# A change to a kernel

A Trainium2 kernel in Tile for eight cores. Each change is traced through the code before it is run; then its result is given, and at the end why.

## The inputs

From the reference program:

~~~python
kernel_name = 'mk_xattn_seq_d1_seqx_r4_61881b'
~~~

The reference program's inputs, by name, type and shape, before any split over the cores:

~~~text
x: bfloat16 [8, 512, 320]
ctx_2048: bfloat16 [8, 1601, 512]
fside_Bx4x4_0: bfloat16 [8, 4, 4]
L0_xattn_w_q: bfloat16 [320, 320]
L0_xattn_w_k: bfloat16 [512, 320]
L0_xattn_w_v: bfloat16 [512, 320]
L0_xattn_w_k_ip: bfloat16 [512, 320]
L0_xattn_w_v_ip: bfloat16 [512, 320]
L0_xattn_w_out: bfloat16 [320, 320]
L0_xattn_b_out: bfloat16 [320]
~~~

## The kernel

This version passes the check below.

~~~python
import numpy as np
import ml_dtypes
import concourse.bass as bass
import concourse.tile as tile
from concourse import mybir
from concourse.libnrt import get_dma_mask_from_physical, logical_to_physical_core_id
from concourse.libnrt import PhysicalAddress
BF = mybir.dt.bfloat16
F32 = mybir.dt.float32
ALU = mybir.AluOpType
ACTF = mybir.ActivationFunctionType
AX = mybir.AxisListType
H, DH, D, C = 20, 16, 320, 512
NQ, NK, NIP = 512, 1593, 8
NT = 12
KPAD = 1664
SHIFT = -20.0
LOW, HIGH = 1e-25, 1e30
TRI = [128, 128, 64]
STAGES = [[2 * k, 2 * k + 1] for k in range(6)]
REST = 6
def input_shard_spec():
    ax = ("core_a", "core_b", "hbm")
    return {
        "x": (ax, None, None),
        "ctx_2048": (ax, None, None),
        "fside_Bx4x4_0": (ax, None, None),
    }
def _constants():
    p = np.arange(128)
    c = np.zeros((128, 32), np.float32)
    c[:, 0:2] = ((p[:, None] % 32) // 16 == np.arange(2)).astype(np.float32)
    c[:, 4:12] = (p[:, None] // 16 == np.arange(8)).astype(np.float32)
    c[:, 12] = p % 32
    c[:, 13:17] = p[:, None] // 32 + 4 * np.arange(4)
    c[:, 17] = (p < 57).astype(np.float32)
    c[:, 18] = ((p >= 64) & (p < 121)).astype(np.float32)
    return c
def kernel(tc, ins, outs):
    nc = tc.nc
    x, ctx, bbox = ins["x"], ins["ctx_2048"], ins["fside_Bx4x4_0"]
    wq, wk, wv = ins["L0_xattn_w_q"], ins["L0_xattn_w_k"], ins["L0_xattn_w_v"]
    wki, wvi = ins["L0_xattn_w_k_ip"], ins["L0_xattn_w_v_ip"]
    wo, bo = ins["L0_xattn_w_out"], ins["L0_xattn_b_out"]
    out = outs[0]
    V, S, P, T = nc.vector, nc.scalar, nc.gpsimd, nc.tensor
    table = nc.inline_tensor(_constants(), name="consts_tab")
    eye = nc.inline_tensor(np.eye(128, dtype=ml_dtypes.bfloat16), name="eye_tab")
    from contextlib import ExitStack
    with ExitStack() as st:
        pool = st.enter_context(tc.tile_pool(name="keep", bufs=1))
        wpool = st.enter_context(tc.tile_pool(name="work", bufs=2))
        pst = ExitStack()
        ppool = pst.enter_context(tc.tile_pool(name="probs", bufs=29))
        ps_s = st.enter_context(tc.psum_pool(name="ps_s", bufs=2))
        ps_p = st.enter_context(tc.psum_pool(name="ps_p", bufs=2))
        every = [pool.tile([128, 8, D], BF, name=f"every{q}") for q in range(4)]
        res = [pool.tile([128, D], BF, name=f"res{q}") for q in range(4)]
        cst = pool.tile([128, 32], F32, name="cst")
        ident = pool.tile([128, 128], BF, name="ident")
        xs = pool.tile([128, 4, D], BF, name="xs")
        cxg = [ppool.tile([128, 3, C], BF, name="cx", tag="pr") for _ in range(5)]
        cx = lambda t: cxg[t // 3][:, t % 3, :]
        zero = pool.tile([128, 512], BF, name="zero")
        wq_s = pool.tile([128, 3, 384], BF, name="wq_s")
        wk_s = pool.tile([128, 4, 384], BF, name="wk_s")
        wv_s = pool.tile([128, 4, D], BF, name="wv_s")
        wki_s = pool.tile([128, 4, D], BF, name="wki_s")
        wvi_s = pool.tile([128, 4, D], BF, name="wvi_s")
        wo_s = pool.tile([128, 3, D], BF, name="wo_s")
        wo_p = pool.tile([128, 3, D], BF, name="wo_p")
        bo_s = pool.tile([128, D], BF, name="bo_s")
        bb_s = pool.tile([128, 16], BF, name="bb_s")
        def ctx_load(eng, a, b):
            eng.dma_start(out=cxg[a // 3][:, a % 3:a % 3 + b - a, :], in_=ctx[0, a * 128:b * 128, :].rearrange("(t p) c -> p t c", p=128))
        nc.sync.dma_start(out=xs[:, 0, :], in_=x[0, 0:128, :])
        nc.scalar.dma_start(out=ident[:], in_=eye[:, :])
        ctx_load(nc.scalar, 0, 2)
        nc.gpsimd.dma_start(out=cst[:], in_=table[:, :])
        nc.sync.dma_start(out=wq_s[:, 0:2, 0:D], in_=wq[0:256, :].rearrange("(t p) d -> p t d", p=128))
        nc.scalar.dma_start(out=wk_s[:, :, 0:D], in_=wk[:, :].rearrange("(t p) d -> p t d", p=128))
        nc.sync.dma_start(out=wq_s[0:64, 2, 0:D], in_=wq[256:320, :])
        ctx_load(nc.sync, 2, 3)
        ctx_load(nc.sync, 3, 6)
        ctx_load(nc.sync, 6, 9)
        ctx_load(nc.sync, 9, 12)
        nc.sync.dma_start(out=cxg[4][0:65, 0, :], in_=ctx[0, 1536:1601, :])
        nc.sync.dma_start(out=xs[:, 1:4, :], in_=x[0, 128:512, :].rearrange("(t p) d -> p t d", p=128))
        nc.sync.dma_start(out=wv_s[:], in_=wv[:, :].rearrange("(t p) d -> p t d", p=128))
        nc.sync.dma_start(out=wki_s[:], in_=wki[:, :].rearrange("(t p) d -> p t d", p=128))
        nc.sync.dma_start(out=wvi_s[:], in_=wvi[:, :].rearrange("(t p) d -> p t d", p=128))
        nc.sync.dma_start(out=wo_s[:, 0:2, :], in_=wo[0:256, :].rearrange("(t p) d -> p t d", p=128))
        nc.sync.dma_start(out=wo_s[0:64, 2, :], in_=wo[256:320, :])
        xT = pool.tile([128, 3, NQ], BF, name="xT")
        QT = pool.tile([128, 3, NQ], BF, name="QT")
        QM = [pool.tile([128, 3, 2, 128], BF, name=f"QM{q}") for q in range(4)]
        cxT = pool.tile([128, 4, KPAD], BF, name="cxT")
        cipT = pool.tile([128, 4, NIP], BF, name="cipT")
        KT = pool.tile([128, 3, KPAD], BF, name="KT")
        KP = pool.tile([128, 3, 128], BF, name="KP")
        VA = pool.tile([128, 13, H, 32], BF, name="VA")
        xb = pool.tile([128, 4, D], F32, name="xb")
        on2 = [pool.tile([128, 3, 4, 32], BF, name=f"on{k}") for k in range(2)]
        warm = pool.tile([128, 1], F32, name="warm")
        V.memset(zero[:], 0.0)
        V.memset(warm[:], 0.0)
        every_out = out.rearrange("b (t p) d -> p t b d", p=128)
        with tc.manual_schedule(engines={mybir.EngineType.PE, mybir.EngineType.Activation, mybir.EngineType.DVE}):
            S.activation(out=warm[:], in_=warm[:], func=ACTF.Exp)
            P.tensor_copy(out=wq_s[:, 0:2, 320:384], in_=wq_s[:, 0:2, 256:320])
            P.tensor_copy(out=wq_s[0:64, 2, 320:384], in_=wq_s[0:64, 2, 256:320])
            P.tensor_copy(out=wk_s[:, :, 320:384], in_=wk_s[:, :, 256:320])
            P.memset(cxT[:, :, 1593:1600], 0.0)
            P.memset(cxT[:, :, 1657:1664], 0.0)
            P.memset(KP[:], 0.0)
            for t in range(13):
                P.memset(VA[:, t, :, :], 1.0)
            P.memset(wo_p[:], 0.0)
            wo_v = wo.rearrange("(u hh d) n -> u hh d n", u=5, hh=4)
            for hh in range(4):
                for k in range(2):
                    P.dma_start(out=wo_p[32 * hh + 16 * k:32 * hh + 16 * k + 16, 0:3 - k, :], in_=wo_v[k::2, hh].rearrange("u d n -> d u n"))
            for k in range(2):
                P.memset(on2[k][:], 0.0)
            P.dma_start(out=bo_s[:], in_=bo.rearrange("(o d) -> o d", o=1).broadcast_to([128, D]))
            P.dma_start(out=bb_s[:], in_=bbox[0].rearrange("(o m) c -> o (m c)", o=1).broadcast_to([128, 16]))
            wt = ps_s.tile([128, 3, 512], F32, name="wt", tag="sc")[:, 0, :]
            def heat(n):
                for _ in range(n):
                    T.matmul(wt, lhsT=zero[:, 0:128], rhs=zero[:], start=True, stop=True)
            def x_T(t, n):
                pt = ps_p.tile([128, 3, 2, 128], BF, name="pt", tag="pp")
                for k in range(n):
                    for c in range(3):
                        T.transpose(pt[0:TRI[c], c, k, :], xs[:, t + k, c * 128:c * 128 + TRI[c]], ident[:])
                w = n * 128
                V.tensor_copy(out=xT[:, 0:2, t * 128:t * 128 + w], in_=pt[:, 0:2, 0:n, :].rearrange("p c k q -> p c (k q)"))
                V.tensor_copy(out=xT[0:64, 2, t * 128:t * 128 + w], in_=pt[0:64, 2, 0:n, :].rearrange("p k q -> p (k q)"))
            def ctx_T(t, early=False):
                pt = ps_p.tile([128, 2, 4, 128], BF, name="pt", tag="pp")
                if t == NT:
                    for c in range(4):
                        T.transpose(pt[:, 0, c, 0:65], cx(t)[0:65, c * 128:(c + 1) * 128], ident[0:65, 0:65])
                    V.tensor_copy(out=cxT[:, :, 1536:1593], in_=pt[:, 0, :, 0:57])
                    V.tensor_copy(out=cxT[:, :, 1600:1657], in_=pt[:, 0, :, 0:57])
                    V.tensor_copy(out=cipT[:], in_=pt[:, 0, :, 57:65])
                    return
                for k in range(2):
                    if early:
                        heat(1)
                    if early and k:
                        pt = ps_p.tile([128, 2, 4, 128], BF, name="pt", tag="pp")
                    for c in range(4):
                        T.transpose(pt[:, k, c, :], cx(t + k)[:, c * 128:(c + 1) * 128], ident[:])
                    if early and k == 0:
                        S.activation(out=cxT[:, :, t * 128:(t + 1) * 128], in_=pt[:, 0], func=ACTF.Copy)
                    elif early:
                        V.tensor_copy(out=cxT[:, :, (t + 1) * 128:(t + 2) * 128], in_=pt[:, 1])
                if not early:
                    V.tensor_copy(out=cxT[:, :, t * 128:(t + 2) * 128].rearrange("p c (t k) -> p t c k", t=2), in_=pt[:])
            def q_proj(g, lo, hi):
                n = hi - lo
                pq = ps_p.tile([128, 512], F32, name="pq", tag="pp")
                for c in range(3):
                    T.matmul(pq[:, 0:n], lhsT=wq_s[0:TRI[c], c, g * 128:(g + 1) * 128], rhs=xT[0:TRI[c], c, lo:hi], start=c == 0, stop=c == 2)
                V.tensor_copy(out=QT[:, g, lo:hi], in_=pq[:, 0:n])
                if lo == 0:
                    masks(0, g)
            def masks(qb, g):
                for hb in range(2):
                    V.tensor_scalar(out=QM[qb][:, g, hb, :], in0=QT[:, g, qb * 128:(qb + 1) * 128],
                                    scalar1=cst[:, hb:hb + 1], scalar2=None, op0=ALU.mult)
            def k_proj(s, g):
                lo, n = s * 256, 256 if s < REST else 128
                pk = ps_p.tile([128, 512], F32, name="pk", tag="pp")
                for c in range(4):
                    T.matmul(pk[:, 0:n], lhsT=wk_s[:, c, g * 128:(g + 1) * 128], rhs=cxT[:, c, lo:lo + n], start=c == 0, stop=c == 3)
                V.tensor_copy(out=KT[:, g, lo:lo + n], in_=pk[:, 0:n])
                if s == REST:
                    for r in range(4):
                        V.tensor_copy(out=KP[32 * r:32 * r + 32, g, 64 * (r % 2):64 * (r % 2) + 64], in_=pk[32 * r:32 * r + 32, 0:64])
            def v_proj(t):
                pv = ps_p.tile([128, D], F32, name="pv", tag="pp")
                for c in range(4):
                    T.matmul(pv[:], lhsT=cxT[:, c, t * 128:(t + 1) * 128], rhs=wv_s[:, c, :], start=c == 0, stop=c == 3)
                V.tensor_copy(out=VA[:, t, :, 0:16], in_=pv[:].rearrange("p (h d) -> p h d", h=H))
                if t == NT:
                    va = VA[:, t, :, :].rearrange("p (u k b) d -> p u k b d", k=2, b=2)
                    for k in range(2):
                        V.tensor_scalar(out=va[:, :, k, :, :], in0=va[:, :, k, :, :],
                                        scalar1=cst[:, 17 + k:18 + k], scalar2=None, op0=ALU.mult)
            def bank_list(qb):
                r = []
                for s in range(6):
                    for g in range(2):
                        for k in range(4):
                            r.append((qb, [(g, k, 2 * s), (g, k, 2 * s + 1)]))
                    if s % 2:
                        for k in range(4):
                            t = 2 * s - 2 + 2 * (k // 2)
                            r.append((qb, [(2, k, t), (2, k, t + 1)]))
                r += [(qb, [(0, 0, NT), (1, 0, NT)]), (qb, [(0, 2, NT), (1, 2, NT)]), (qb, [(2, 0, NT), (2, 0, NT)])]
                return r
            banks = []
            for qb in range(4):
                banks += bank_list(qb)
            chunks = []
            k = 0
            while k < len(banks):
                n = 3
                chunks.append(list(range(k, min(k + n, len(banks)))))
                k += n
            where = {}
            def s_mm(ci, ch):
                n = len(ch)
                ps = ps_s.tile([128, 3, 2, 256], F32, name="sc", tag="sc")
                pr = ppool.tile([128, 3, 4, 128], BF, name="pr", tag="pr")
                for j in range(2):
                    for i, b in enumerate(ch):
                        qb, sl = banks[b]
                        g, r, t = sl[j]
                        if t == NT:
                            rows = slice(32 * r, 32 * r + 64)
                            lhsT = KP[rows, g, :]
                        else:
                            rows = slice(32 * r, 32 * r + 32)
                            lhsT = KT[rows, g, t * 128:(t + 1) * 128]
                        T.matmul(ps[:, i, j, :], lhsT=lhsT, rhs=QM[qb][rows, g, :, :].rearrange("p h q -> p (h q)"), start=True, stop=True,
                                 tile_position=(rows.start, 0))
                S.activation(out=pr[:, 0:n, :, :].rearrange("p n h q -> p n (h q)"), in_=ps[:, 0:n, :, :].rearrange("p n j q -> p n (j q)"),
                             func=ACTF.Exp, bias=SHIFT, scale=0.25)
                for i, b in enumerate(ch):
                    where[b] = (pr, i, ci)
            acc = {}
            seen = set()
            def av(bs):
                for j in range(2):
                    todo = []
                    for b in bs:
                        qb, sl = banks[b]
                        pr, i, _ = where[b]
                        g, r, t = sl[j]
                        if t == NT and g == 2 and j:
                            continue
                        for rr in ((r, r + 1) if t == NT else (r,)):
                            for hb in range(2):
                                todo.append((8 * g + 2 * (rr % 2 if g == 2 else rr) + hb, t, pr[:, i, 2 * j + hb, :]))
                    for h, t, rhs in todo:
                        u, hh = h // 4, h % 4
                        if (qb, u == 4) not in acc:
                            acc[qb, u == 4] = ps_p.tile([128, 1 if u == 4 else 4, 128], F32, name="acc", tag="pp")
                        a, col = acc[qb, u == 4], u % 4
                        key = (qb, u == 4, hh)
                        T.matmul(a[32 * hh:32 * hh + 32, col, :], lhsT=VA[:, t, h, :], rhs=rhs,
                                 start=key not in seen, stop=True, skip_group_check=True, tile_position=(0, 32 * hh))
                        seen.add(key)
            PI = pool.tile([128, 2, NQ], BF, name="PI")
            VWo = pool.tile([128, 2, D], BF, name="VWo")
            bdk = pool.tile([128, 3, 8, NIP], BF, name="bdk")
            bdv = pool.tile([128, 3, 8, NIP], BF, name="bdv")
            sip = pool.tile([128, 4, H, NIP], F32, name="sip")
            mx = pool.tile([128, 4, H], F32, name="mx")
            pn = pool.tile([128, 4, H, NIP], BF, name="pn")
            mk = pool.tile([128, 4, 8], F32, name="mk")
            def ip_kv(w, bd):
                if True:
                    pk = ps_p.tile([128, 3, NIP], F32, name="pki", tag="pp")
                    for g in range(3):
                        for c in range(4):
                            T.matmul(pk[0:TRI[g], g, :], lhsT=w[:, c, g * 128:g * 128 + TRI[g]], rhs=cipT[:, c, :],
                                     start=c == 0, stop=c == 3)
                    for g in range(3):
                        n = TRI[g]
                        V.tensor_tensor(out=bd[0:n, g, :, :], in0=pk[0:n, g, :].unsqueeze(1).broadcast_to([n, 8, NIP]),
                                        in1=cst[0:n, 4:12].unsqueeze(2).broadcast_to([n, 8, NIP]), op=ALU.mult)
            def ip_mask():
                bx = wpool.tile([128, 4, 4], F32, name="bx")
                V.tensor_copy(out=bx[:], in_=bb_s[:].rearrange("p (m c) -> p m c", m=4))
                V.tensor_scalar(out=bx[:, :, 0:3:2], in0=bx[:, :, 0:3:2], scalar1=31.0, scalar2=None, op0=ALU.mult)
                V.tensor_scalar(out=bx[:, :, 1:4:2], in0=bx[:, :, 1:4:2], scalar1=15.0, scalar2=None, op0=ALU.mult)
                inx = wpool.tile([128, 4], F32, name="inx")
                tmp = wpool.tile([128, 4], F32, name="tmp4")
                V.tensor_scalar(out=inx[:], in0=bx[:, :, 0], scalar1=cst[:, 12:13], scalar2=None, op0=ALU.is_le)
                V.tensor_scalar(out=tmp[:], in0=bx[:, :, 2], scalar1=cst[:, 12:13], scalar2=None, op0=ALU.is_ge)
                V.tensor_tensor(out=inx[:], in0=inx[:], in1=tmp[:], op=ALU.mult)
                iny = wpool.tile([128, 4, 4], F32, name="iny")
                tm2 = wpool.tile([128, 4, 4], F32, name="tm2")
                yb = cst[:, 13:17].unsqueeze(2).broadcast_to([128, 4, 4])
                V.tensor_tensor(out=iny[:], in0=yb, in1=bx[:, :, 1].unsqueeze(1).broadcast_to([128, 4, 4]), op=ALU.is_ge)
                V.tensor_tensor(out=tm2[:], in0=yb, in1=bx[:, :, 3].unsqueeze(1).broadcast_to([128, 4, 4]), op=ALU.is_le)
                V.tensor_tensor(out=iny[:], in0=iny[:], in1=tm2[:], op=ALU.mult)
                V.tensor_tensor(out=iny[:], in0=iny[:], in1=inx[:].unsqueeze(1).broadcast_to([128, 4, 4]), op=ALU.mult)
                anyb = wpool.tile([128, 4], F32, name="anyb")
                V.tensor_reduce(out=anyb[:], in_=iny[:], axis=AX.X, op=ALU.max)
                V.tensor_scalar(out=mk[:, :, 0:4], in0=anyb[:].unsqueeze(2).broadcast_to([128, 4, 4]), scalar1=-10000.0, scalar2=None, op0=ALU.mult)
                V.tensor_scalar(out=mk[:, :, 4:8], in0=iny[:], scalar1=10000.0, scalar2=-10000.0, op0=ALU.mult, op1=ALU.add)
            def ip_score(qb):
                pi = ps_p.tile([128, H, NIP], F32, name="pi", tag="pp")
                for g in range(3):
                    n = TRI[g]
                    T.matmul(pi[:, 8 * g:8 * g + n // 16, :].rearrange("p h j -> p (h j)"), lhsT=QT[0:n, g, qb * 128:(qb + 1) * 128],
                             rhs=bdk[0:n, g, 0:n // 16, :].rearrange("p h j -> p (h j)"), start=True, stop=True)
                V.scalar_tensor_tensor(out=sip[:, qb, :, :], in0=pi[:], scalar=0.25,
                                       in1=mk[:, qb, :].unsqueeze(1).broadcast_to([128, H, NIP]), op0=ALU.mult, op1=ALU.add)
            def ip_max():
                V.tensor_reduce(out=mx[:], in_=sip[:], axis=AX.X, op=ALU.max)
                V.tensor_tensor(out=sip[:], in0=sip[:], in1=mx[:].unsqueeze(3).broadcast_to([128, 4, H, NIP]), op=ALU.subtract)
            def ip_exp():
                S.activation(out=sip[:], in_=sip[:], func=ACTF.Exp)
            def ip_norm():
                V.tensor_reduce(out=mx[:], in_=sip[:], axis=AX.X, op=ALU.add)
                V.reciprocal(out=mx[:], in_=mx[:])
                V.tensor_tensor(out=pn[:], in0=sip[:], in1=mx[:].unsqueeze(3).broadcast_to([128, 4, H, NIP]), op=ALU.mult)
            def ip_T(c, n):
                pt = ps_p.tile([128, 512], BF, name="pt", tag="pp")
                for qb in range(4):
                    T.transpose(pt[0:n, qb * 128:(qb + 1) * 128],
                                pn[:, qb, 16 * c:16 * c + n // 8, :].rearrange("p h j -> p (h j)"), ident[:])
                V.tensor_copy(out=PI[0:n, c, :], in_=pt[0:n, :])
            def ip_vwo(g):
                n = TRI[g]
                o, m = ((0, 64), (64, 64), (0, 32))[g]
                pw = ps_p.tile([128, D], F32, name="pw", tag="pp")
                T.matmul(pw[o:o + m, :], lhsT=bdv[0:n, g, 0:n // 16, :].rearrange("p h j -> p (h j)"), rhs=wo_s[0:n, g, :], start=True, stop=True)
                V.tensor_copy(out=VWo[o:o + m, g // 2, :], in_=pw[o:o + m, :])
            def xb_add():
                for t in range(4):
                    P.tensor_tensor(out=xb[:, t, :], in0=xs[:, t, :], in1=bo_s[:], op=ALU.add)
            oTs = {}
            us = {}
            lall = pool.tile([128, 4, 20], F32, name="lall")
            fmine = pool.tile([1, 16], F32, name="fmine")
            fall = pool.tile([1, 8, 16], F32, name="fall")
            fbad = pool.tile([1, 1], mybir.dt.int32, name="fbad")
            ones = pool.tile([128, 1], BF, name="ones")
            P.memset(ones[:], 1.0)
            P.memset(fmine[:], 1.0)
            pos = {}
            def fin_a(qb, last):
                if qb not in us:
                    us[qb] = wpool.tile([128, 5, 4, 32], F32, name="u")
                u = us[qb]
                lo, hi = (4, 5) if last else (0, 4)
                V.transpose(u[:, lo:hi, :, :].rearrange("p u a d -> p (u a d)"), acc[qb, last][:].rearrange("p u q -> p (u q)"))
                V.tensor_copy(out=lall[:, qb, lo * 4:hi * 4], in_=u[:, lo:hi, :, 16])
                rl = wpool.tile([128, 5, 4, 1], F32, name="rl")
                V.reciprocal(out=rl[:, lo:hi], in_=u[:, lo:hi, :, 16:17])
                on = on2[qb % 2]
                for k in range(1 if last else 2):
                    V.tensor_tensor(out=on[:, lo // 2:(hi + 1) // 2, :, 16 * k:16 * k + 16], in0=u[:, lo + k:hi:2, :, 0:16],
                                    in1=rl[:, lo + k:hi:2].broadcast_to([128, (hi - lo + 1) // 2, 4, 16]), op=ALU.mult)
                if qb not in oTs:
                    oTs[qb] = wpool.tile([128, 3, 128], BF, name="oT")
                lo, hi = (2, 3) if last else (0, 2)
                V.transpose(oTs[qb][:, lo:hi, :].rearrange("p u q -> p (u q)"), on[:, lo:hi].rearrange("p u a d -> p (u a d)"))
            def fin_ip(qb):
                po = pos[qb] = ps_p.tile([128, D], F32, name="po", tag="pp")
                qs = slice(qb * 128, (qb + 1) * 128)
                T.matmul(po[:], lhsT=PI[:, 0, qs], rhs=VWo[:, 0, :], start=True, stop=False)
                T.matmul(po[:], lhsT=PI[0:32, 1, qs], rhs=VWo[0:32, 1, :], start=False, stop=False)
            def fin_b(qb):
                fin_ip(qb)
                oT, po = oTs[qb], pos[qb]
                for u in range(3):
                    T.matmul(po[:], lhsT=oT[:, u, :], rhs=wo_p[:, u, :], start=False, stop=u == 2)
                V.tensor_tensor(out=res[qb][:], in0=po[:], in1=xb[:, qb, :], op=ALU.add)
            def check():
                cl = wpool.tile([128, 80], F32, name="cl")
                lf = lall[:].rearrange("p a h -> p (a h)")
                V.tensor_scalar(out=cl[:], in0=lf, scalar1=LOW, scalar2=HIGH, op0=ALU.max, op1=ALU.min)
                V.tensor_tensor(out=cl[:], in0=cl[:], in1=lf, op=ALU.is_equal)
                ok = wpool.tile([128, 1], F32, name="ok")
                V.tensor_reduce(out=ok[:], in_=cl[:], axis=AX.X, op=ALU.min)
                okb = wpool.tile([128, 1], BF, name="okb")
                V.tensor_copy(out=okb[:], in_=ok[:])
                pc = ps_p.tile([1, 1], F32, name="pc", tag="pp")
                T.matmul(pc[:], lhsT=okb[:], rhs=ones[:], start=True, stop=True)
                V.tensor_scalar(out=fmine[:, 0:1], in0=pc[:], scalar1=127.5, scalar2=None, op0=ALU.is_ge)
            cst_ = ExitStack()
            cc = cst_.enter_context(tc.collective(replica_groups=[list(range(8))], shared_outs=[e[:] for e in every] + [fall[:]], sems=5))
            def send(qb):
                ev = every[qb]
                recv = cc.sems[qb]
                for arm in tc.SwitchCoreId([mybir.EngineType.Pool, mybir.EngineType.SP], n=128):
                    r = arm.logical % 8
                    dst = logical_to_physical_core_id(arm.logical - r, 0, trn_type="TRN2")
                    pa = PhysicalAddress.from_phys(dst, node_id=0)
                    if r:
                        mask = get_dma_mask_from_physical(int(arm) % 128, dst)
                        cc.remote_dma(ev[:, r, :], res[qb][:], remote_sem=recv, pid=pa.pnc, routing_id=pa.rid, dma_engine_mask=mask)
                    else:
                        if qb == 0:
                            cc.wait_entry_barrier(synchronizes=[])
                        nsem = sum(get_dma_mask_from_physical(logical_to_physical_core_id(arm.logical + k, 0, trn_type="TRN2"),
                                                              int(arm) % 128).bit_count() for k in range(1, 8))
                        nc.sync.dma_start(out=every_out[:, qb, 0, :], in_=res[qb][:])
                        cc.wait_inc(recv, nsem, acquire=[ev[:]])
                        nc.sync.dma_start(out=every_out[:, qb, 1:8, :], in_=ev[:, 1:8, :])
            fill = []
            def F(name, cost, fn, *a):
                fill.append((name, cost, fn, a))
            def VF(ts):
                for t in ts:
                    F(f"v{t}", 656, v_proj, t)
            def KF(*ks):
                for s, g in ks:
                    F(f"k{s}{g}", 264 if s == REST else 526, k_proj, s, g)
            def CF(*ts):
                for t in ts:
                    F(f"c{t}", 528 if t < NT else 264, ctx_T, t)
            KF((0, 1))
            CF(2)
            KF((1, 0), (1, 1))
            CF(4)
            F("q2", 200, q_proj, 2, 0, 128)
            KF((0, 2), (1, 2), (2, 0))
            CF(6)
            KF((2, 1), (3, 0))
            CF(8)
            KF((3, 1), (2, 2), (3, 2), (4, 0))
            CF(10)
            KF((4, 1), (5, 0))
            CF(12)
            KF((5, 1), (4, 2), (5, 2))
            F("x1", 400, x_T, 1, 2)
            KF((6, 0))
            F("x3", 200, x_T, 3, 1)
            KF((6, 1), (6, 2))
            for g in range(3):
                F(f"q{g}r", 590, q_proj, g, 128, 512)
            for g in range(3):
                F(f"m1{g}", 0, masks, 1, g)
            VF(range(6))
            F("ipm", 0, ip_mask)
            F("xb", 0, xb_add)
            VF(range(6, 13))
            F("ipk", 700, ip_kv, wki_s, bdk)
            F("ipv", 700, ip_kv, wvi_s, bdv)
            for qb in range(4):
                F(f"ips{qb}", 700, ip_score, qb)
            F("ipx", 0, ip_max)
            for qb in range(2, 4):
                for g in range(3):
                    F(f"m{qb}{g}", 0, masks, qb, g)
            fill = fill[::-1]
            done = set()
            def pop():
                name, cost, fn, a = fill.pop()
                fn(*a)
                done.add(name)
                return cost
            heat(5)
            x_T(0, 1)
            ctx_T(0, True)
            q_proj(0, 0, 128)
            k_proj(0, 0)
            q_proj(1, 0, 128)
            def needs(b):
                qb, sl = banks[b]
                r = set()
                for g, _, t in sl:
                    s = t // 2
                    if (s, g) != (0, 0):
                        r.add(f"k{s}{g}")
                    if qb:
                        r.add(f"m{qb}{g}")
                    elif g == 2:
                        r.add("q2")
                return r
            later = []
            groups = []
            for qb in range(4):
                own = [b for b in range(len(banks)) if banks[b][0] == qb]
                g2 = [b for b in own if banks[b][1][0][0] == 2]
                main = own if qb == 3 else [b for b in own if b not in g2]
                for lst, last in ((main, False), (g2, True)):
                    if last and qb == 3:
                        continue
                    part = [lst[k:k + 2] for k in range(0, len(lst), 2)]
                    for k, p in enumerate(part):
                        groups.append((p, qb, last, k == len(part) - 1))
            nch = len(chunks)
            LAG = 70
            ip_end = 0
            ngrp = 0
            cur = 0
            budget = 0
            out_done = set()
            used = 0
            def av_ok():
                if ngrp >= len(groups):
                    return False
                g, qb, _, _ = groups[ngrp]
                if qb == 3 and any(banks[b][1][0][0] == 2 for b in g) and 2 not in out_done:
                    return False
                return all(b in where and where[b][2] <= cur - 2 for b in g) and all(f"v{t}" in done for b in g for _, _, t in banks[b][1])
            def fin_send(qb):
                fin_b(qb)
                send(qb)
                out_done.add(qb)
            while cur < nch or ngrp < len(groups) or later:
                if cur < nch:
                    ch = chunks[cur]
                    s_mm(cur, ch)
                budget = min(budget, 0) + 850
                for b in [b for c in chunks[cur + 1:cur + (3 if cur > 1 else 2)] for b in c]:
                    while not needs(b) <= done:
                        budget -= pop()
                for item in [l for l in later if l[0] <= cur]:
                    later.remove(item)
                    item[1](*item[2])
                    budget -= 300
                lag = len(where) - used
                burst = not fill or lag > LAG
                tasks = 0
                while budget > 0:
                    if burst and av_ok():
                        g, qb, last, end = groups[ngrp]
                        av(g)
                        budget -= 140
                        lag -= len(g)
                        used += len(g)
                        ngrp += 1
                        if end:
                            fin_a(qb, last)
                            if qb == 3:
                                fin_a(qb, True)
                            if last or qb == 3:
                                t0 = max(cur + 3, ip_end)
                                later.append((t0, fin_send, (qb,)))
                    elif fill and not (tasks and acc):
                        budget -= pop()
                        tasks += fill == [] or fill[-1][1] > 0
                        if not fill:
                            later.append((cur + 3, ip_exp, ()))
                            later.append((cur + 5, ip_norm, ()))
                            later.append((cur + 8, ip_T, (0, 128)))
                            later.append((cur + 9, ip_T, (1, 32)))
                            for g in range(3):
                                later.append((cur + 4 + g, ip_vwo, (g,)))
                            ip_end = cur + 11
                    else:
                        break
                cur += 1
            check()
        cc.remote_dma_broadcast_einops(fall[:], fmine[:], remote_sem=cc.sems[4], repeat="R p f -> S p R f")
        cc.wait_inc(cc.sems[4], 16, acquire=[fall[:]])
        cst_.close()
        fmin = wpool.tile([1, 1], F32, name="fmin")
        V.tensor_reduce(out=fmin[:], in_=fall[:].rearrange("p r f -> p (r f)"), axis=AX.X, op=ALU.min)
        V.tensor_scalar(out=fbad[:], in0=fmin[:], scalar1=0.5, scalar2=None, op0=ALU.is_lt)
        bad = nc.values_load(fbad[0:1, 0:1], min_val=0, max_val=1, skip_runtime_bounds_check_because="a comparison gives 0 or 1")
        pst.close()
        with tc.If(bad > 0, preferred_fallthrough_block=False), ExitStack() as sst:
            fpool = sst.enter_context(tc.tile_pool(name="slow", bufs=2))
            rall = fpool.tile([128, 4, D], BF, name="rall")
            with tc.For_i(0, 4, 1) as qi:
                qst = fpool.tile([128, 3, 128], BF, name="qst")
                V.tensor_copy(out=qst[:], in_=QT[:, :, bass.ds(qi * 128, 128)])
                pist = fpool.tile([128, 2, 128], BF, name="pist")
                V.tensor_copy(out=pist[:, 0, :], in_=PI[:, 0, bass.ds(qi * 128, 128)])
                V.tensor_copy(out=pist[0:32, 1, :], in_=PI[0:32, 1, bass.ds(qi * 128, 128)])
                onq = fpool.tile([128, H, DH], BF, name="onq")
                for h in range(H):
                    g, k = h // 8, h % 8
                    off = 64 * ((k // 2) % 2)
                    qm = fpool.tile([128, 128], BF, name="qm")
                    V.tensor_scalar(out=qm[:], in0=qst[:, g, :], scalar1=cst[:, 4 + k:5 + k], scalar2=None, op0=ALU.mult)
                    sa = ps_s.tile([128, 3, 512], F32, name="sa", tag="sc")
                    for j in range(3):
                        T.matmul(sa[:, j, :], lhsT=qm[:], rhs=KT[:, g, j * 512:(j + 1) * 512], start=True, stop=True)
                    sb = ps_s.tile([128, 3, 512], F32, name="sb", tag="sc")
                    T.matmul(sb[:, 0, 0:57], lhsT=qm[:], rhs=KT[:, g, 1536:1593], start=True, stop=True)
                    m2 = fpool.tile([128, 2], F32, name="m2")
                    V.tensor_reduce(out=m2[:, 0:1], in_=sa[:].rearrange("p a k -> p (a k)"), axis=AX.X, op=ALU.max)
                    V.tensor_reduce(out=m2[:, 1:2], in_=sb[:, 0, 0:57], axis=AX.X, op=ALU.max)
                    mb = fpool.tile([128, 1], F32, name="mb")
                    V.tensor_reduce(out=mb[:], in_=m2[:], axis=AX.X, op=ALU.max)
                    V.tensor_scalar(out=mb[:], in0=mb[:], scalar1=-0.25, scalar2=None, op0=ALU.mult)
                    pa = fpool.tile([128, 12, 128], BF, name="pa")
                    pb = fpool.tile([128, 128], BF, name="pb")
                    V.memset(pb[:], 0.0)
                    S.activation(out=pa[:].rearrange("p a k -> p (a k)"), in_=sa[:].rearrange("p a k -> p (a k)"), func=ACTF.Exp, bias=mb[:], scale=0.25)
                    S.activation(out=pb[:, off:off + 57], in_=sb[:, 0, 0:57], func=ACTF.Exp, bias=mb[:], scale=0.25)
                    pT = fpool.tile([128, 12, 128], BF, name="pT")
                    pT2 = fpool.tile([128, 128], BF, name="pT2")
                    for lo, hi in ((0, 6), (6, 13)):
                        tp = ps_p.tile([128, 7, 128], BF, name="tp", tag="pp")
                        for t in range(lo, hi):
                            T.transpose(tp[:, t - lo, :], pa[:, t, :] if t < NT else pb[:], ident[:])
                        V.tensor_copy(out=pT[:, lo:min(hi, NT), :], in_=tp[:, 0:min(hi, NT) - lo, :])
                        if hi > NT:
                            V.tensor_copy(out=pT2[:], in_=tp[:, NT - lo, :])
                    oa = ps_p.tile([128, 32], F32, name="oa", tag="pp")
                    for t in range(13):
                        T.matmul(oa[:], lhsT=pT[:, t, :] if t < NT else pT2[:], rhs=VA[:, t, h, :], start=t == 0, stop=t == NT)
                    r1 = fpool.tile([128, 1], F32, name="r1")
                    V.reciprocal(out=r1[:], in_=oa[:, 16:17])
                    V.tensor_scalar(out=onq[:, h, :], in0=oa[:, 0:16], scalar1=r1[:], scalar2=None, op0=ALU.mult)
                tp = ps_p.tile([128, 3, 128], BF, name="tp2", tag="pp")
                onf = onq[:].rearrange("p h d -> p (h d)")
                for c in range(3):
                    T.transpose(tp[0:TRI[c], c, :], onf[:, c * 128:c * 128 + TRI[c]], ident[:])
                oq = fpool.tile([128, 3, 128], BF, name="oq")
                V.tensor_copy(out=oq[:, 0:2, :], in_=tp[:, 0:2, :])
                V.tensor_copy(out=oq[0:64, 2, :], in_=tp[0:64, 2, :])
                po = ps_p.tile([128, D], F32, name="pq2", tag="pp")
                T.matmul(po[:], lhsT=pist[:, 0, :], rhs=VWo[:, 0, :], start=True, stop=False)
                T.matmul(po[:], lhsT=pist[0:32, 1, :], rhs=VWo[0:32, 1, :], start=False, stop=False)
                for c in range(3):
                    n = TRI[c]
                    T.matmul(po[:], lhsT=oq[0:n, c, :], rhs=wo_s[0:n, c, :], start=False, stop=c == 2)
                V.tensor_tensor(out=rall[:, bass.ds(qi, 1), :].rearrange("p a d -> p (a d)"), in0=po[:],
                                in1=xb[:, bass.ds(qi, 1), :].rearrange("p a d -> p (a d)"), op=ALU.add)
            with tc.collective(replica_groups=[list(range(8))], shared_outs=[e[:] for e in every], sems=1) as c2:
                for qb in range(4):
                    c2.remote_dma_broadcast_einops(every[qb][:], rall[:, qb, :], remote_sem=c2.sems[0], repeat="R p f -> S p R f")
                c2.wait_inc(c2.sems[0], 64, acquire=[e[:] for e in every])
            for qb in range(4):
                nc.sync.dma_start(out=every_out[:, qb, :, :], in_=every[qb][:])
~~~

## The check

Each version is built for the chip and then run in the instruction-level simulator with its race detector on. The run must end, and the outputs must be finite and agree with the reference within bounds. A version can fail by a data race, a semaphore race, a deadlock, NaN or inf, wrong values, a read of memory that it has not written, or a refusal by the build. The simulator fills memory that was never written with NaN and refuses most reads of bytes that still belong to an earlier tile. Tile gives a tile its slot at its first write; tiles of one tag take their slots in the order in which the code first writes them, while other ready work may be reordered; a deadlock over slots is found when the kernel is built.

## Change 1, to the kernel above

~~~diff
--- before.py
+++ after.py
@@ -195,11 +195,16 @@
                     for g in range(2):
                         for k in range(4):
                             r.append((qb, [(g, k, 2 * s), (g, k, 2 * s + 1)]))
-                    if s % 2:
+                    if s % 2 and qb < 3:
                         for k in range(4):
                             t = 2 * s - 2 + 2 * (k // 2)
                             r.append((qb, [(2, k, t), (2, k, t + 1)]))
-                r += [(qb, [(0, 0, NT), (1, 0, NT)]), (qb, [(0, 2, NT), (1, 2, NT)]), (qb, [(2, 0, NT), (2, 0, NT)])]
+                r += [(qb, [(0, 0, NT), (1, 0, NT)]), (qb, [(0, 2, NT), (1, 2, NT)])]
+                if qb == 3:
+                    for t in (0, 4, 8):
+                        for k in range(4):
+                            r.append((qb, [(2, k, t + 2 * (k // 2)), (2, k, t + 2 * (k // 2) + 1)]))
+                r.append((qb, [(2, 0, NT), (2, 0, NT)]))
                 return r
             banks = []
             for qb in range(4):
@@ -364,18 +369,30 @@
                 for u in range(3):
                     T.matmul(po[:], lhsT=oT[:, u, :], rhs=wo_p[:, u, :], start=False, stop=u == 2)
                 V.tensor_tensor(out=res[qb][:], in0=po[:], in1=xb[:, qb, :], op=ALU.add)
-            def check():
-                cl = wpool.tile([128, 80], F32, name="cl")
-                lf = lall[:].rearrange("p a h -> p (a h)")
-                V.tensor_scalar(out=cl[:], in0=lf, scalar1=LOW, scalar2=HIGH, op0=ALU.max, op1=ALU.min)
-                V.tensor_tensor(out=cl[:], in0=cl[:], in1=lf, op=ALU.is_equal)
-                ok = wpool.tile([128, 1], F32, name="ok")
-                V.tensor_reduce(out=ok[:], in_=cl[:], axis=AX.X, op=ALU.min)
+            oks = [pool.tile([128, 1], F32, name=f"ok{k}") for k in range(2)]
+            def check(src, k):
+                n = src.shape[1]
+                cl = wpool.tile([128, 76], F32, name="cl")
+                V.tensor_scalar(out=cl[:, 0:n], in0=src, scalar1=LOW, scalar2=HIGH, op0=ALU.max, op1=ALU.min)
+                V.tensor_tensor(out=cl[:, 0:n], in0=cl[:, 0:n], in1=src, op=ALU.is_equal)
+                V.tensor_reduce(out=oks[k][:], in_=cl[:, 0:n], axis=AX.X, op=ALU.min)
+            lflat = lall[:].rearrange("p a h -> p (a h)")
+            def fin_early():
+                fin_ip(3)
+                for u in range(2):
+                    T.matmul(pos[3][:], lhsT=oTs[3][:, u, :], rhs=wo_p[:, u, :], start=False, stop=False)
+                check(lflat[:, 0:76], 0)
+            def fin_last():
+                fin_a(3, True)
+                T.matmul(pos[3][:], lhsT=oTs[3][:, 2, :], rhs=wo_p[:, 2, :], start=False, stop=True)
+                check(lflat[:, 76:80], 1)
                 okb = wpool.tile([128, 1], BF, name="okb")
-                V.tensor_copy(out=okb[:], in_=ok[:])
+                V.tensor_tensor(out=okb[:], in0=oks[0][:], in1=oks[1][:], op=ALU.mult)
+                V.tensor_tensor(out=res[3][:], in0=pos[3][:], in1=xb[:, 3, :], op=ALU.add)
                 pc = ps_p.tile([1, 1], F32, name="pc", tag="pp")
                 T.matmul(pc[:], lhsT=okb[:], rhs=ones[:], start=True, stop=True)
                 V.tensor_scalar(out=fmine[:, 0:1], in0=pc[:], scalar1=127.5, scalar2=None, op0=ALU.is_ge)
+                send(3)
             cst_ = ExitStack()
             cc = cst_.enter_context(tc.collective(replica_groups=[list(range(8))], shared_outs=[e[:] for e in every] + [fall[:]], sems=5))
             def send(qb):
@@ -422,22 +439,23 @@
             KF((4, 1), (5, 0))
             CF(12)
             KF((5, 1), (4, 2), (5, 2))
-            F("x1", 400, x_T, 1, 2)
-            KF((6, 0))
-            F("x3", 200, x_T, 3, 1)
-            KF((6, 1), (6, 2))
+            F("x1", 200, x_T, 1, 1)
+            KF((6, 0), (6, 1), (6, 2))
             for g in range(3):
-                F(f"q{g}r", 590, q_proj, g, 128, 512)
+                F(f"q{g}r", 200, q_proj, g, 128, 256)
             for g in range(3):
                 F(f"m1{g}", 0, masks, 1, g)
             VF(range(6))
             F("ipm", 0, ip_mask)
             F("xb", 0, xb_add)
             VF(range(6, 13))
-            F("ipk", 700, ip_kv, wki_s, bdk)
-            F("ipv", 700, ip_kv, wvi_s, bdv)
+            F("x2", 400, x_T, 2, 2)
+            for g in range(3):
+                F(f"q{g}s", 400, q_proj, g, 256, 512)
+            F("ipk", 250, ip_kv, wki_s, bdk)
+            F("ipv", 250, ip_kv, wvi_s, bdv)
             for qb in range(4):
-                F(f"ips{qb}", 700, ip_score, qb)
+                F(f"ips{qb}", 250, ip_score, qb)
             F("ipx", 0, ip_max)
             for qb in range(2, 4):
                 for g in range(3):
@@ -472,16 +490,14 @@
             for qb in range(4):
                 own = [b for b in range(len(banks)) if banks[b][0] == qb]
                 g2 = [b for b in own if banks[b][1][0][0] == 2]
-                main = own if qb == 3 else [b for b in own if b not in g2]
+                main = [b for b in own if b not in g2]
                 for lst, last in ((main, False), (g2, True)):
-                    if last and qb == 3:
-                        continue
                     part = [lst[k:k + 2] for k in range(0, len(lst), 2)]
                     for k, p in enumerate(part):
                         groups.append((p, qb, last, k == len(part) - 1))
             nch = len(chunks)
             LAG = 70
-            ip_end = 0
+            ip_end = 10 ** 9
             ngrp = 0
             cur = 0
             budget = 0
@@ -491,8 +507,6 @@
                 if ngrp >= len(groups):
                     return False
                 g, qb, _, _ = groups[ngrp]
-                if qb == 3 and any(banks[b][1][0][0] == 2 for b in g) and 2 not in out_done:
-                    return False
                 return all(b in where and where[b][2] <= cur - 2 for b in g) and all(f"v{t}" in done for b in g for _, _, t in banks[b][1])
             def fin_send(qb):
                 fin_b(qb)
@@ -506,31 +520,35 @@
                 for b in [b for c in chunks[cur + 1:cur + (3 if cur > 1 else 2)] for b in c]:
                     while not needs(b) <= done:
                         budget -= pop()
-                for item in [l for l in later if l[0] <= cur]:
+                for item in [l for l in later if l[0] <= cur and (l[1] is not fin_send or cur >= ip_end)]:
                     later.remove(item)
                     item[1](*item[2])
                     budget -= 300
                 lag = len(where) - used
+                thin = lambda: fill and fill[-1][1] <= 250 and acc
                 burst = not fill or lag > LAG
                 tasks = 0
                 while budget > 0:
-                    if burst and av_ok():
+                    if av_ok() and (burst or (tasks and lag > 12 and was_thin)) and not (thin() and not tasks):
                         g, qb, last, end = groups[ngrp]
                         av(g)
                         budget -= 140
                         lag -= len(g)
                         used += len(g)
                         ngrp += 1
-                        if end:
+                        if end and qb == 3 and last:
+                            fin_last()
+                        elif end:
                             fin_a(qb, last)
                             if qb == 3:
-                                fin_a(qb, True)
-                            if last or qb == 3:
-                                t0 = max(cur + 3, ip_end)
+                                later.append((cur + 3, fin_early, ()))
+                            if last:
+                                t0 = cur + 3
                                 later.append((t0, fin_send, (qb,)))
                     elif fill and not (tasks and acc):
+                        was_thin = bool(thin())
+                        tasks += fill[-1][1] > 0
                         budget -= pop()
-                        tasks += fill == [] or fill[-1][1] > 0
                         if not fill:
                             later.append((cur + 3, ip_exp, ()))
                             later.append((cur + 5, ip_norm, ()))
@@ -542,7 +560,6 @@
                     else:
                         break
                 cur += 1
-            check()
         cc.remote_dma_broadcast_einops(fall[:], fmine[:], remote_sem=cc.sems[4], repeat="R p f -> S p R f")
         cc.wait_inc(cc.sems[4], 16, acquire=[fall[:]])
         cst_.close()
~~~

### Trace

1. Hunks in order.
 - `bank_list`: for qb 3 the twelve g=2 banks move behind the two NT main banks.
 - `check` is split over persistent `oks[0..1]`. New `fin_early` and `fin_last` hold `pos[3]` (PSUM tag "pp") open.
 - Fill list: `x_T(1,1)`, `q_proj(g,128,256)`, then after the v tiles `x_T(2,2)` and `q_proj(g,256,512)`; ip costs become 250.
 - Groups: qb 3 is split like the others, and the `2 not in out_done` guard goes.
 - `ip_end = 10 ** 9` until fill empties. `fin_send` waits for it.
 - Loop: `thin`/`was_thin` interleave av with cheap fill. The final `check()` goes.

2. Bank list. Each qb has 48+12+3 = 63 banks; 252 banks make 84 chunks of 3. For qb 3, main is banks 189..238 (50, 25 groups) and g2 is 239..251 (13, 7 groups). The old bases `2*s-2` for s=1,3,5 are 0, 4, 8, the same as the new `(0, 4, 8)`. The filter `banks[b][1][0][0] == 2` puts both NT banks (first slot g=0) in main. In `s_mm` both slots of a bank keep one row tile, and different row tiles go to different `i`, hence different 2 KiB banks. No key is lost.

3. New Q split. `x_T(1,1)` writes xT columns 128:256, and `q_proj(g,128,256)` reads those. `x_T(2,2)` writes 256:512 before the `q{g}s` tasks read it. `ip_score` and the masks for qb 2 and 3 come later in `fill`. Every QT column is written before its reader, and `m1` reads only 128:256.

4. Does the loop hit a name error? `was_thin` is read only after `tasks` is non-zero, and `tasks` rises one line after `was_thin` is set. Closed. `thin()` with empty fill returns a falsy list. `send` and `cc` are bound before `fin_last` is called.

5. Fill by hand at 850 per trip. The k/c part with x1 costs 13038 and the three `q r` 600, done at cur 15. Then cur 16: m1, v0, v1; 17: v2; 18: v3; 19: v4, v5; 20: v6; 21: v7; 22: v8, v9. At cur 23 `where` holds 72, so lag 72 > 70: two groups, used 4. Cur 24: lag 71, six groups, used 16. Cur 25 to 27: v10, v11, v12, one each because `acc` is non-empty. Cur 28: lag 71, seven groups, used 30. Cur 29 to 32: x2 and three q s. Cur 33: ipk, then five groups (used 40). Cur 34: ipv, four groups (48). Cur 35: ips0, four groups: main of qb 0 ends, used 56. Cur 36: ips1, g2 of qb 0 ends. Cur 37 and 38: ips2, ips3, used 81. Cur 39: ipx and the zero-cost masks empty fill, so `ip_end` = 50.

6. "probs" slots (29): can a tile wait for a later av? g2 banks are held until main ends, so live tiles count. At `s_mm(23)` 24 are live; the five `cx` tiles ended at c12, about cur 12. At cur 28: 29 chunks less chunks 0..4 = 24. At cur 33, used 30 covers banks 0..15 and 20..33, releasing chunks 0..4 and 7..10: 34−9 = 25. At cur 34, 35−12 = 23; at cur 35, 36−14 = 22. The peak stays under 29, and the count falls after that.

7. `oT` has two slots ("work", bufs=2). Could `fin_a(2, False)` come before `fin_b(0)`, now that `fin_send` waits for `ip_end`? qb 1 main needs banks 123,124 (chunk 41), so it ends at cur 43 and its g2 at cur 45. `fin_send(0)` and `fin_send(1)` run at cur 50. qb 2 main needs banks 186,187 (chunk 62), so cur 64 at the earliest. Two `oT` tiles suffice, and `u` is freed inside `fin_a` already. ip_vwo at 43..45 and ip_T at 47, 48 precede cur 50, so `VWo` and `PI` are written before `fin_ip`.

8. "pp" has two one-bank slots. At each point there is one `acc` plus one transient tile. When acc(0,True) starts, acc(0,False) has already been read by `V.transpose` in `fin_a`, earlier in code order. With the guard removed: qb 3 no longer opens both accumulators together, and `fin_send(2)` comes near cur 68, long before acc(3,True) at cur 82. No circular wait there.

9. Can `fin_last` run before `fin_early`, leaving `pos[3]` missing? Main's last group (237,238) is in chunk 79, so cur 81; av does up to six groups a trip against 1.5 arriving, so it is caught up. `fin_early` is queued for cur 84, before that trip's av. g2's last groups (249,250) and (251) are in chunk 83, hence cur 85. So `fin_early` is first. At cur 84 acc(3,True) holds one slot and `pos[3]` takes the other, since acc(3,False) and po of qb 2 are released. No pp tile is requested until `pc`, after `fin_a(3, True)` has read acc(3,True). No slot deadlock.

10. Open accumulation in `pos[3]`. `fin_ip` starts it with `start=True`; u=0,1 and later u=2 add with `start=False`. Between them av writes acc(3,True) with start flags. The Trainium skill's PSUM page says such a start clears bits only in its own 2 KiB bank and quadrants; the two tiles lie in different banks. The sum survives. u=0,1 read `oTs[3][:, 0:2]`, written by `fin_a(3, False)`; u=2 reads the slice that `fin_a(3, True)` writes, and `on2[1][:, 2, :, 16:32]` keeps its memset zeros.

11. Check values. Columns 0:76 are 3*20+16, all written by cur 81; 76:80 come from `lall[:, 3, 16:20]` in `fin_a(3, True)`. `cl[:, 0:n]` is written before it is read. `oks` are fp32 in "keep", and the product of 0/1 in bf16 is exact. `pc` ≥ 127.5 as before. All are legal VectorE operands with at most one PSUM input.

12. `send(3)` follows `res[3]`; it still uses `cc.sems[3]`, and the order 0,1,2,3 holds, with the entry barrier in qb 0. The `fall` broadcast still follows `fmine`, written by VectorE just before. No increment changes.

13. Weighing: no fault found. The riskiest new access is `pos[3]`, held across av groups with both pp slots taken; it is closed by `later.append((cur + 3, fin_early, ()))` at 81 against the `cur - 2` rule that delays `fin_last` to 85. The forecast is a pass.

Verdict before the run: it passes the check (chance of passing: 88 in 100).

### Result

The version passed the check.

## Why change 1 passed

A near version read memory that it had not written, or went out of bounds:

~~~text
concourse.bass_interp.WorkerFailure: Worker process crashed during simulation: 1 (exit code 1), 2 (exit code 1), 3 (exit code 1), 4 (exit code 1), 5 (exit code 1), 6 (exit code 1), 7 (exit code 1), 8 (exit code 1)
Worker 1 raised RuntimeError: Attempt to read data for sbuf tensor PI_206 (id: 47) accessed memory that's uninitialized
(The other workers' errors are in this exception's `raised`, and on stderr.)
~~~

From that version to this one:

~~~diff
--- before.py
+++ after.py
@@ -498,5 +498,5 @@
             nch = len(chunks)
             LAG = 70
-            ip_end = 0
+            ip_end = 10 ** 9
             ngrp = 0
             cur = 0
@@ -521,5 +521,5 @@
                     while not needs(b) <= done:
                         budget -= pop()
-                for item in [l for l in later if l[0] <= cur]:
+                for item in [l for l in later if l[0] <= cur and (l[1] is not fin_send or cur >= ip_end)]:
                     later.remove(item)
                     item[1](*item[2])
@@ -544,5 +544,5 @@
                                 later.append((cur + 3, fin_early, ()))
                             if last:
-                                t0 = max(cur + 3, ip_end)
+                                t0 = cur + 3
                                 later.append((t0, fin_send, (qb,)))
                     elif fill and not (tasks and acc):
~~~

The change runs av between cheap fill tasks, so qb 0 finishes while fill still holds ip tasks, before `ip_vwo` and `ip_T` are queued. By the printed costs, its last g=2 group goes at cur 36 and queues `fin_send` for cur 39. Fill empties only in trip 39, after that trip has served `later`; it then queues `ip_vwo` for 43 to 45 and `ip_T` for 47 and 48. `fin_b` calls `fin_ip`, which reads `PI[:, 0, qs]` and `VWo`.

In the near version `ip_end = 0` made `t0 = max(cur + 3, ip_end)` equal 39, so `fin_ip(0)` was issued before any write of `PI`. The message says this: `PI_206` "accessed memory that's uninitialized". That `fin_ip(0)` is the reader is likely; the message names no instruction.

Here `ip_end = 10 ** 9` with `cur >= ip_end` in the `later` filter holds every `fin_send` until fill is empty and `ip_end = cur + 11`, which is 50. The test is made when the item is served, so a value fixed at queueing no longer matters.

The kernel before the change also had `ip_end = 0` and the `max`. There av ran only under `burst`, with lag above 70 or fill empty, which likely kept qb 0 behind fill; its trips are not recounted. The rule that memory must be written before it is read comes from the check and the message; the order comes from the code.

On a chip. No chip run of this version is shown, and a pass in the simulator leaves that open.

The trace in hindsight. The forecast was right. Step 7 decided it: `fin_send(0)` at cur 50, after `ip_T` at 47 and 48; the recount agrees, and the near run confirms that `PI` was the exposed tile. Step 13 ranks `pos[3]` as riskiest, though the neighbouring failure lay in step 7's gate.

Step 6, "the count falls after that", is false: live "probs" tiles fall from 22 at cur 35 to 14 at cur 39, then rise to 15 at cur 40, still under 29.

Step 9, "up to six groups a trip", is false: a budget of 850 at 140 each allows seven, as step 5 counts at cur 28.

Step 10, "Between them av writes acc(3,True) with start flags", is false: the first g=2 group (239,240) goes at cur 82 and puts all four `hh` keys in `seen`, so the av writes between `fin_early` at cur 84 and u=2 at cur 85 have `start=False`. The sum survives either way, since the tiles lie in different banks.

The pass settles the doubts about slots and order for the simulator. No second fault was named.

To carry over. When a change to a build-time work scheduler lets a consumer finish earlier, check that its start is gated on the producers having been issued, and that a bound such as `ip_end` is tested when the item is served and not fixed at queueing with its initial value.
